# A change to a kernel

A Trainium2 kernel in raw Bass. Each change is traced through the code before it is run; then its result is given, and at the end why.

## The inputs

From the reference program:

~~~python
kernel_name = 'mk_gnn_resnorm_d2_gnn_r16_2f83c0'
~~~

The reference program's inputs, by name, type and shape:

~~~text
x: float32 [2500, 128]
src: int32 [82500]
dst: int32 [82500]
edge_attr_100: float32 [82500, 100]
edge_weight: float32 [82500]
L0_gnn_mlp_w1: float32 [6, 100, 128]
L0_gnn_mlp_b1: float32 [6, 128]
L0_gnn_mlp_w2: float32 [6, 128, 128]
L0_gnn_mlp_b2: float32 [6, 128]
L0_gnn_conv_w1: float32 [6, 128, 128]
L0_gnn_conv_w2: float32 [6, 128, 128]
L0_gnn_conv_b2: float32 [6, 128]
L0_gnn_lin_w: float32 [6, 128, 128]
L0_gnn_lin_b: float32 [6, 128]
L1_gnn_W1: float32 [3, 128, 128]
L1_gnn_b1: float32 [3, 128]
L1_gnn_W2: float32 [3, 128, 128]
L1_gnn_b2: float32 [3, 128]
L1_gnn_eps: float32 [3]
~~~

## The kernel

This version passes the check below. Parts that the changes do not touch are left out, as marked.

~~~python
import concourse.bass as bass
from concourse import mybir
from contextlib import ExitStack
import math
P = 128
N = 2500
E = 82500
F = 128
G = 100
L0 = 6
L1 = 3
TPG = 4
GE = TPG * P
M = 3
U = 168
J = U // M
BLK = 125
BLOCKS = -(-N // BLK)
NP_GROUPS = J
NQ_GROUPS = J * (M - 1)
REAL = -(-E // GE)
PT = NP_GROUPS * TPG
RT = PT - BLOCKS
QT = -(-E // P) - RT
assert QT <= NQ_GROUPS * TPG
AS, RS = 4, 7
assert J * (M - 1) % RS == 0 and U % AS == 0 and J % 2 == 0
BG = -(-REAL // L0)
BT = BG * TPG
NG = BG * L0
EP = NG * GE
FAR = 4096
REC = 104
EACH = -(-E // P)
CLEARS, REC_LOADS, REC_RING = 13, 4, 3
REC_STARTS = [c * RT // REC_LOADS for c in range(REC_LOADS + 1)]
REC_MAX = -(-RT // REC_LOADS)
CLEAR_PARTS = 16
KEEP = 4
COL_LOCAL, COL_DST, COL_CUT = 101, 102, 103
WIN, PWIN = 32, 128
KMAX = N // WIN + 1
FILL_CHUNK, FILL_FIRST = 4, 14
CH = 512
NCH = -(-N // CH)
NP = NCH * CH
START_MAX = N
NCOL = N + WIN
AGG = N + PWIN
NB = NP // P
PAD = 2 * TPG
AHEAD = NCH
LEAD = 4
PRIME = 4
EARLY_STEP = [72, 120, 159]
EARLY = len(EARLY_STEP)
ADD_LAG = 6
COUNT_MAX = 255
LOW = P
RANK_BLOCKS = 2
RANK_CHUNKS = [(b, min(b + RANK_BLOCKS, BLOCKS)) for b in range(0, BLOCKS, RANK_BLOCKS)]
CUTOFF = 10.0
LN2 = math.log(2.0)
XCLAMP = 40.0
LOG_MAX = 50.0
LN_EPS = 1e-5
EW_W1, EW_W2, EW_N = 0, F, 2 * F
ONES_ROW = 96
# ... lines 69 to 71 left out
def count_steps():
    bounds, steps = [1] + EARLY_STEP, []
    for first, end in zip(bounds, EARLY_STEP):
        steps += [first + 3 + 5 * j + t for j in range((end - first - 5) // 5) for t in range(TPG)]
    return steps[:BT]
COUNT_STEP = count_steps()
assert len(COUNT_STEP) == BT
def use_of(u):
    return u // M * (M - 1) + u % M - 1
def group_of(use):
    return use // (M - 1) * M + use % (M - 1) + 1
def added_before(step):
    return sum(not permuted(u) for u in range(step - ADD_LAG))
def gathers_of(g):
    return max(0, min(TPG, QT - g * TPG))
def permuted(u):
    return u % M == 0
def gnn_program(nc, xT_d, srcc_d, dst_d, plan_d, ew_d, attr_d, rec_d, edge_w_d, b2_d, first_w_d, node_w_d, gin_w_d,
                ident_d, iota_d, out_d):
    f32, i32, bf16, i16 = mybir.dt.float32, mybir.dt.int32, mybir.dt.bfloat16, mybir.dt.int16
    ACT, ALU, AX = mybir.ActivationFunctionType, mybir.AluOpType, mybir.AxisListType
    RMAX = bass.bass_isa.ReduceOp.max
    perm_d = nc.dram_tensor("permuted", [PT * P, REC], f32, kind="Internal").ap()
    attrp_d = nc.dram_tensor("attr_permuted", [NP_GROUPS, G1, GE], f32, kind="Internal").ap()
    select_d = nc.dram_tensor("src_select", [NP_GROUPS, P, GE], f32, kind="Internal").ap()
    table_d = [nc.dram_tensor(f"node_table{i}", [NP, F], f32, kind="Internal").ap() for i in range(2)]
    with ExitStack() as ctx:
        def sb(name, shape, dt=f32):
            return ctx.enter_context(nc.sbuf_tensor(name, shape, dt))
        def psum(name, n):
            return [ctx.enter_context(nc.psum_tensor(f"{name}{i}", [P, 512], f32)) for i in range(n)]
        def sem(name):
            return ctx.enter_context(nc.semaphore(name))
        def slot_sems(name, n=M):
            return [sem(f"{name}{i}") for i in range(n)]
        hT = sb("hT", [P, NP])
        aggT = sb("aggT", [P, AGG])
        ident_lane = sb("ident_lane", [P, P + 1])
        ident, lane = ident_lane[:, 0:P], ident_lane[:, P:P + 1]
        mean_mat = sb("mean_mat", [P, P])
        ones_row = sb("ones_row", [1, P])
        iota = sb("iota", [P, NB * WIN + 1], i16)
# ... lines 114 to 151 left out
        TABLES, ALL = (4 * TPG + 5) * NG, (NB + 1) * NCOL // 2
        ends, ends_all = (t.rearrange("p (a g) -> p a g", a=2) for t in (ends, ends_all))
        def after(start, n):
            return scratch[:, start:start + n], start + n
# ... lines 156 to 168 left out
        tile_i, at = after(at, RT)
        slot_i, tile_i = slot_i.bitcast(i32), tile_i.bitcast(i32)
        assert at <= ALL
        rec = rec.rearrange("p (s t r) -> p s t r", s=REC_RING, r=REC)
        size_up, size_tiles, pos_i = size_up.bitcast(i32), size_tiles.bitcast(i32), pos_i.bitcast(i32)
        hi_mid = sb("hi_mid", [P, 2, NP], bf16)
        table = hi_mid[:, :, :].rearrange("p a n -> p (a n)").bitcast(f32)
        bucket = table[:, 0:BLOCKS * RT // 2].bitcast(bf16)
        src_low = sb("src_low", [P, NG * TPG], i16)
        src_pair = sb("src_pair", [P, NG * TPG], i16)
        low_hot = sb("low_hot", [P, 2, LOW], bf16)
        pair_hot = sb("pair_hot", [P, 2, NB * WIN], bf16)
        upper = low_hot[:, 0, :]
        dst_hot = sb("dst_hot", [P, 2, TPG, WIN], bf16)
        ones_mat = sb("ones_mat", [P, P], bf16)
        still = sb("still", [P, 1], bf16)
        rel_count = sb("rel_count", [P, BT])
        low_count = sb("low_count", [P, BT])
        pair_count = sb("pair_count", [P, BT])
        each_src = sb("each_src", [P, 1], i32)
        each_rel = sb("each_rel", [P, 1])
        most_edges = sb("most_edges", [P, NCH + 1])
        most_edges_i = sb("most_edges_i", [P, 1], i32)
        buffers = sb("buffers", [P, AS + 2, GE])
        attr = buffers[0:G1, 0:AS]
        select = buffers[:, AS:AS + 2]
        xT = buffers[:, 0:NCH, :].rearrange("p c n -> p (c n)")
        spare = buffers[:, :, :].rearrange("p c n -> p (c n)")
        above, spare_at = spare[:, 0:(BLOCKS + 1) * RT // 2].bitcast(bf16), (BLOCKS + 1) * RT // 2
        tile_after = spare[:, 0:PT * (BLOCKS - 1) // 2].bitcast(bf16)
# ... lines 199 to 202 left out
        pends_all = spare[:, 5 * GE:5 * GE + 2 * PT]
        rows = sb("rows", [P, RS, GE])
        stage = rows[:, 0:NCH, :]
        plan = rows[:, NCH, 0:NG + EARLY]
        pbase_f = rows[:, NCH, GE - PT:GE]
        pends = rows[:, NCH + 1, 0:2 * PT]
        assert NG + EARLY + PT <= GE and 2 * PT <= GE and RS >= NCH + 2
        win_now = sb("win_now", [P, WIN])
        pwin_now = sb("pwin_now", [P, PWIN])
        xc = sb("xc", [P, 2, GE])
        first_w = xc[:, 1, 0:F]
        ex_msg = sb("ex_msg", [P, 4, GE])
        ex, msg = ex_msg[:, 0:2, :], ex_msg[:, 2:4, :]
        stage_one, step_one = ex[:, 0, :], ex[:, 1, :]
        hid = sb("hid", [P, 3, GE])
        lg = msg
        picked = hid[:, 2, :]
        kept_attr = [ex[:, 0, :], ex[:, 1, :], buffers[:, 0, :], buffers[:, 1, :]]
        kept_select = [msg[:, 0, :], msg[:, 1, :], buffers[:, 2, :], buffers[:, 3, :]]
        read_back = hid[:, :, 0:TPG * REC].rearrange("p b (j r) -> p b j r", r=REC)
        hot = sb("hot", [P, (M - 1) * TPG, WIN])
        phot = sb("phot", [P, TPG, PWIN])
        in_window = phot[:, :, :].rearrange("p t w -> p (t w)")[:, 0:3 * BT].rearrange("p (j q) -> p j q", j=3)
        lo = ex_msg[:, :, :].rearrange("p b n -> p (b n)").bitcast(bf16)[:, 0:NP]
        hi, mid, lo = parts = [hi_mid[:, 0, :], hi_mid[:, 1, :], lo]
        ps_h, ps_w, (ps_a, ps_g) = (psum(name, 2) for name in ("ps_h", "ps_w", "ps_a"))
        ps_turn = [ps_a, ps_g]
        ps_rank = ps_h + ps_w + ps_turn
        ps_pair = ctx.enter_context(nc.psum_tensor("ps_pair", [P, 1024], f32))
        ps_t = [ps_pair[:, 0:512], ps_pair[:, 512:1024]]
        ps_c = ps_pair[:, 0:(NB + 1) * WIN]
        ps_dev = [t[:, :] for t in ps_h] + ps_t
        dst_in, first_in, plan_in, consts_in, consts_set = (sem(s) for s in
            ("dst_in", "first_in", "plan_in", "consts_in", "consts_set"))
        pre, ends_set, bases_set = sem("pre"), sem("ends_set"), sem("bases_set")
        ends_reduced, cosine_done, ready = sem("ends_reduced"), sem("cosine_done"), sem("ready")
        length_set, rec_in, perm_clear = sem("length_set"), slot_sems("rec_in", REC_LOADS), sem("perm_clear")
        buckets_set, rank_sum, rank_used = sem("buckets_set"), sem("rank_sum"), sem("rank_used")
        rec_set, pends_set, pends_reduced = (sem(s) for s in ("rec_set", "pends_set", "pends_reduced"))
        scattered = slot_sems("scattered", REC_RING)
        perm_in, perm_turned, perm_kept, perm_stored = (slot_sems("perm_in", 3), sem("perm_turned"), sem("perm_kept"),
                                                        slot_sems("perm_stored", KEEP))
        select_set, kept_clear = sem("select_set"), sem("kept_clear")
        edge_w_in, node_w_in, gin_w_in = sem("edge_w_in"), sem("node_w_in"), sem("gin_w_in")
        primed, seed_kept, seeded = sem("primed"), sem("seed_kept"), slot_sems("seeded")
        gin_w_free = sem("gin_w_free")
        b1_set, cb2_set, eps1_set = sem("b1_set"), sem("cb2_set"), sem("eps1_set")
        table_in = sem("table_in")
        early_set, counts_clear = sem("early_set"), sem("counts_clear")
        attr_in, rows_in = slot_sems("attr_in", AS), slot_sems("rows_in", RS)
        select_in, node_rows_in = slot_sems("select_in", 2), sem("node_rows_in")
        src_in = sem("src_in")
        mm1_done, log_done, ssp_done = (slot_sems(s) for s in ("mm1_", "log_", "ssp_"))
        mm2_done, msg_done, agg_done, add_done = (slot_sems(s) for s in
                                                            ("mm2_", "msg_", "agg_", "add_"))
        exp_done = sem("exp_done")
        hot_equal, hot_done = sem("hot_equal"), sem("hot_done")
        select_done, picked_done = sem("select_done"), sem("picked_done")
        part_added = slot_sems("part_added", TPG - 1)
        win_set, count_slices = sem("win_set"), sem("count_slices")
        shift_set = sem("shift_set")
# ... lines 264 to 284 left out
        def load_starts(engine, starts, first, most):
            return nc.values_load_multi_w_load_instructions(starts[0:1, bass.ds(first, TPG)], engines=(engine,),
                                                            min_val=0, max_val=most,
                                                            skip_runtime_bounds_check_because="clamped where written")[1]
        def load_start(engine, starts, at, most):
            return nc.values_load_multi_w_load_instructions(starts[0:1, bass.ds(at, 1)], engines=(engine,),
                                                            min_val=0, max_val=most,
                                                            skip_runtime_bounds_check_because="clamped where written")[1][0]
        def load_passes(eng):
            eng.wait_ge(ready, 1)
            return eng.value_load(passes[0:1, 0:1], min_val=1, max_val=KMAX)
        def load_each_passes(eng):
            return eng.value_load(each_passes[0:1, 0:1], min_val=1, max_val=KMAX)
        class Steps:
            def __init__(self, eng, sem):
                self.eng, self.sem, self.n = eng, sem, 0
            def did(self, op):
                op.then_inc(self.sem, 1)
                self.n += 1
            def sync(self):
                self.eng.wait_ge(self.sem, self.n)
        class Uses:
            def __init__(self, eng, n):
                self.eng, self.n, self.regs = eng, n, {}
            def ready(self, *uses):
                for u in uses:
                    self.value(u)
                return self
            def reg(self, each, index, scale=1):
                key = (each, index, scale)
                if key not in self.regs:
                    self.regs[key] = self.eng.snap((self.n * each + index) * scale)
                return self.regs[key]
            def value(self, u):
                return self.reg(J, u // M + 1 + PRIME)
            def wait(self, sems, u):
                self.eng.wait_ge(sems[u % M], self.value(u))
            def wait_part(self, t, u):
                self.eng.wait_ge(part_added[t], self.value(u))
            def wait_step(self, sem, u):
                self.eng.wait_ge(sem, self.reg(U, u + 1))
            def wait_permuted(self, sem, u):
                self.eng.wait_ge(sem, self.value(u))
            def wait_count(self, sem, j):
                self.eng.wait_ge(sem, self.reg(BG, j + 2))
            def wait_attr(self, u):
                self.eng.wait_ge(attr_in[u % AS], self.reg(U // AS, u // AS + 1, 16))
            def wait_select(self, u):
                self.eng.wait_ge(select_in[u // M % 2], self.reg(J // 2, u // M // 2 + 1, 16))
        def wait_rows(eng, done, u):
            use = use_of(u)
            absent = [sum(TPG - gathers_of(a) for a in range(J * (M - 1)) if a % RS == use % RS and a <= b) * 16
                      for b in (J * (M - 1), use)]
            each = J * (M - 1) // RS * TPG * 16
            landed = (use // RS + 1) * (TPG * 16) - absent[1]
            eng.wait_ge(rows_in[use % RS], eng.snap(done * (each - absent[0]) + landed))
        def tiles_at(i):
            return [q for q in range(BT) if COUNT_STEP[q] == i]
        def counted_until(step):
            return sum(at < step for at in COUNT_STEP) // TPG
        def wait_scattered(eng, c):
            eng.wait_ge(scattered[c % REC_RING], sum(REC_STARTS[d + 1] - REC_STARTS[d] for d in range(c % REC_RING, c + 1, REC_RING)) * 16)
        def nodes_in(c):
            return min(CH, N - c * CH)
        def col(t, c):
            return t[:, c * CH:(c + 1) * CH]
        def load_early(eng, c, least=0):
            return eng.value_load(early_now[0:1, c:c + 1], min_val=least, max_val=EARLY)
        def load_most_edges(eng):
            eng.wait_ge(counts_ready, 1)
            return eng.value_load(most_edges_i[0:1, 0:1], min_val=0, max_val=COUNT_MAX + 1)
        block = ctx.enter_context(nc.Block())
        @block.sync
        def _(sp):
# ... lines 359 to 365 left out
            def edge_weights(layer):
                sp.dma_start(edge_w[:, :], edge_w_d[bass.ds(layer, 1)].rearrange("a p t -> (a p) t")
                             ).then_inc(edge_w_in, 16)
                sp.dma_start(b2_row[:, :], b2_d[bass.ds(layer, 1)].rearrange("a p t -> (a p) t")
                             ).then_inc(edge_w_in, 16)
# ... lines 371 to 374 left out
            for c in range(CLEARS):
                sp.dma_start(zeros[:, c, :], aggT[:, 0:PT * REC // CLEARS]).then_inc(perm_clear, 16)
            for c in range(REC_LOADS):
                first, end = REC_STARTS[c], REC_STARTS[c + 1]
                if c >= REC_RING:
                    wait_scattered(sp, c - REC_RING)
                sp.dma_start(rec[:, c % REC_RING, 0:end - first, :], rec_d[:, first:end, :]).then_inc(rec_in[c], 16)
            for c in range(REC_LOADS - REC_RING, REC_LOADS):
                wait_scattered(sp, c)
            groups = perm_d.rearrange("(g p j) r -> g p j r", j=TPG, p=P)
            def store_turned(g):
                sp.wait_ge(perm_kept, g + 1)
                sp.dma_start(attrp_d[g], kept_attr[g % KEEP][0:G1, :]).then_inc(perm_stored[g % KEEP], 16)
                sp.dma_start(select_d[g], kept_select[g % KEEP]).then_inc(perm_stored[g % KEEP], 16)
            for g in range(NP_GROUPS):
                if g >= 3:
                    sp.wait_ge(perm_turned, g - 2)
                sp.dma_start(read_back[:, g % 3], groups[g]).then_inc(perm_in[g % 3], 16)
                if g >= 3:
                    store_turned(g - 3)
            for g in range(NP_GROUPS - 3, NP_GROUPS):
                store_turned(g)
            for b in range(KEEP):
                sp.wait_ge(perm_stored[b], len(range(b, NP_GROUPS, KEEP)) * 32)
            K = load_passes(sp)
            def node_rows(half, rows_stored, rows_used):
                sp.wait_ge(table_in, rows_stored)
                sp.wait_ge(mm2_done[(U - 1) % M], rows_used)
                sp.dma_start(table.rearrange("p (b f) -> p b f", f=F), table_blocks[half]).then_inc(node_rows_in, 16)
            def edge_loads(layer):
# ... lines 405 to 443 left out
        def _(pool):
# ... lines 445 to 456 left out
            for c in range(REC_LOADS):
                pool.wait_ge(rec_set, c + 2)
                pool.sem_inc(gate, 1)
                for t in range(REC_STARTS[c], REC_STARTS[c + 1]):
                    pool.indirect_dma_start(
                        out=perm_d[:, :], out_offset=bass.IndirectOffsetOnAxis(ap=pos_i[:, t:t + 1], axis=0),
                        in_=rec[:, c % REC_RING, t - REC_STARTS[c], :], in_offset=None).then_inc(scattered[c % REC_RING], 16)
            pool.wait_ge(bases_set, 1)
            pool.memset(buffers[:, 0:2, :], 0.0).then_inc(kept_clear, 1)
            for c in range(REC_LOADS - REC_RING, REC_LOADS):
                wait_scattered(pool, c)
            for c in range(CLEAR_PARTS):
                pool.memset(scratch[:, c * ALL // CLEAR_PARTS:(c + 1) * ALL // CLEAR_PARTS], 0.0).then_inc(counts_clear, 1)
            def gather_group(g, use, table):
                for t in range(gathers_of(g)):
                    pool.indirect_dma_start(
                        out=rows[:, use % RS, t * F:(t + 1) * F], out_offset=None, in_=table[:, :],
                        in_offset=bass.IndirectOffsetOnAxis(ap=src_all[:, g * TPG + t:g * TPG + t + 1], axis=0),
                    ).then_inc(rows_in[use % RS], 16)
            pool.wait_ge(table_in, 16 * NCH)
            pool.sem_inc(gate, 1)
            for use in range(AHEAD):
                gather_group(use, use, table_d[0])
            pool.wait_ge(pends_set, 1)
            pool.partition_all_reduce(pends_all, pends, P, RMAX).then_inc(pends_reduced, 1)
            K = load_passes(pool)
            def gather(layer, half, pair):
                pool.wait_ge(table_in, layer * (16 * NCH) + 16 * NCH)
                pool.sem_inc(gate, 1)
                with pool.Fori(0, K) as k:
                    uses = Uses(pool, layer * K + k)
                    def gather_uses(first, last):
                        for use in range(first, last):
                            uses.wait(msg_done, group_of(use - RS))
                            pool.sem_inc(gate, 1)
                            gather_group(use, use, table_d[half])
                    if half == 0:
                        with pool.If(pair + k > 0):
                            gather_uses(0, AHEAD)
                        gather_uses(AHEAD, U - J)
                    else:
                        gather_uses(0, U - J)
# ... lines 499 to 518 left out
        def _(pe):
# ... lines 520 to 523 left out
            def project(d, c, m, copied):
                pe.wait_ge(proj_copied, copied)
                for j in range(CH // P):
                    mm = pe.matmul(ps_t[d % 2][:, j * P:(j + 1) * P], hT[:, c * CH + j * P:c * CH + (j + 1) * P],
                                   m, start=True, stop=True)
                mm.then_inc(proj_done, 1)
            pe.wait_ge(first_in, 32)
            for c in range(NCH):
                project(c, c, first_w, c + 1)
            pe.wait_ge(consts_in, 16 * 3)
            pe.wait_ge(consts_set, 8)
            pe.wait_ge(buckets_set, 1)
            for i in range(2 * len(RANK_CHUNKS)):
                first, end = RANK_CHUNKS[i % len(RANK_CHUNKS)]
                if i >= len(ps_rank):
                    pe.wait_ge(rank_used, i + 1 - len(ps_rank))
                pe.matmul(ps_rank[i % len(ps_rank)][:, 0:(end - first) * RT],
                          ones_mat[:, :] if i < len(RANK_CHUNKS) else upper, bucket[:, first * RT:end * RT],
                          start=True, stop=True).then_inc(rank_sum, 1)
            pe.wait_ge(rank_used, 2 * len(RANK_CHUNKS))
            for g in range(NP_GROUPS):
                pe.wait_ge(perm_in[g % 3], (g // 3 + 1) * 16)
                if g >= 2:
                    pe.wait_ge(perm_kept, g - 1)
                for t in range(TPG):
                    pe.matmul(ps_h[g % 2][0:REC, t * P:(t + 1) * P], read_back[:, g % 3, t, :], ident,
                              start=True, stop=True)
                pe.wait_ge(select_set, g + 1)
                for t in range(TPG):
                    mm = pe.matmul(ps_w[g % 2][:, t * P:(t + 1) * P], xc[:, g % 2, t * P:(t + 1) * P], ident,
                                   start=True, stop=True)
                mm.then_inc(perm_turned, 1)
            pe.wait_ge(perm_kept, NP_GROUPS)
            K = load_passes(pe)
            def select_rows(uses, u, layer):
                starts = load_starts(mybir.EngineType.PE, block_i, u // M * TPG + PAD, (BLOCKS - 1) * F)
                uses.wait_select(u)
                if u == 0:
                    pe.wait_ge(node_rows_in, layer * 16 + 16)
                uses.wait_permuted(picked_done, u - M)
                for t in range(TPG):
                    mm = pe.matmul(ps_g[:, t * F:(t + 1) * F], select[:, u // M % 2, t * P:(t + 1) * P],
                                   table[:, bass.ds(starts[t], F)], start=True, stop=True)
                mm.then_inc(select_done, 1)
            def second_product(uses, u, layer):
                if permuted(u):
                    select_rows(uses, u, layer)
                uses.wait(ssp_done, u)
                uses.wait(seeded, u)
                for t in range(TPG):
                    mm = pe.matmul(ps_w[u % 2][:, t * F:(t + 1) * F], hid[:, u % 2, t * P:(t + 1) * P],
                                   edge_w[:, EW_W2:EW_W2 + F], start=False, stop=(t == TPG - 1), skip_group_check=True)
                mm.then_inc(mm2_done[u % M], 1)
            def aggregate(uses, u):
                uses.wait(msg_done, u)
# ... lines 579 to 581 left out
                for t in range(TPG):
# ... lines 583 to 585 left out
                    else:
                        mm = pe.matmul(ps_a[:, 0:WIN], msg[:, u % 2, t * F:(t + 1) * F], hot[:, (u % M - 1) * TPG + t, :],
                                       start=(t == 0), stop=(t == TPG - 1))
                mm.then_inc(agg_done[u % M], 1)
            def count_tile(uses, q):
                j, t = q // TPG, q % TPG
                uses.wait_count(tile_hot[t], j)
                if t == 0:
                    uses.wait_count(count_added, j - 1)
                for first in range(0, NB * WIN, 512):
                    end = min(first + 512, NB * WIN)
                    pe.matmul(ps_c[:, first:end], low_hot[:, q % 2, :], pair_hot[:, q % 2, first:end],
                              start=(t == 0), stop=(t == TPG - 1), skip_group_check=True)
                pe.matmul(ps_c[t * WIN:(t + 1) * WIN, NB * WIN:(NB + 1) * WIN], ones_mat[:, 0:WIN], dst_hot[:, j % 2, t, :],
                          start=False, stop=(t == TPG - 1), skip_group_check=True).then_inc(tile_counted[t], 1)
            def chunk_prod1(start, done):
                pe.wait_ge(proj_copied, done + (NCH + 1))
                pe.matmul(ps_t[0], node_w[:, NW_CW2:NW_CW2 + F], aggT[:, bass.ds(start, CH)],
                          start=True, stop=True).then_inc(n_prod1, 1)
            def chunk_prod2(done):
                pe.wait_ge(n_ssp, done)
                pe.matmul(ps_t[1], node_w[:, NW_LIN:NW_LIN + F], step_one, start=True, stop=True
                          ).then_inc(n_prod2, 1)
            def chunk_project(done):
                pe.wait_ge(h_done, done)
                for j in range(CH // P):
                    mm = pe.matmul(ps_t[0][:, j * P:(j + 1) * P], step_one[:, j * P:(j + 1) * P],
                                   node_w[:, NW_NEXT:NW_NEXT + F], start=True, stop=True)
                mm.then_inc(proj_done, 1)
            def prime(layer):
                pe.wait_ge(edge_w_in, layer * 32 + 32)
                pe.wait_ge(b1_set, layer + 1)
                pe.wait_ge(h_kept, layer * NCH + 1)
                for j in range(2):
                    for t in range(TPG):
                        mm = pe.matmul(ps_w[j][:, t * F:(t + 1) * F], ones_row[:, :], b2_row[:, :], start=(t == 0),
                                       stop=(t == TPG - 1), skip_group_check=True)
                mm.then_inc(primed, 1)
            def keep_turning(n):
                for i in range(n):
                    pe.matmul(ps_g[:, 0:GE], ones_mat[:, :], still[:, :].broadcast_to([P, GE]), start=True, stop=True)
# ... lines 627 to 692 left out
            def centre(r, c):
                pe.wait_ge(h_done, (r * L1 + L0) * NCH - (NCH - 1 - c) * r)
                if c >= len(ps_dev):
                    pe.wait_ge(ln_done, r * NCH + c + 1 - len(ps_dev))
                pe.matmul(ps_dev[c % len(ps_dev)], centring, col(hT, c), start=True, stop=False)
                pe.matmul(ps_dev[c % len(ps_dev)], centring, col(xT, c), start=False, stop=True).then_inc(ln_dev, 1)
            def variance(r, c):
                pe.wait_ge(ln_sq, r * NCH + c + 1)
                if r:
                    pe.wait_ge(h_done, (r * L1 + L0) * NCH)
                if c >= 2:
                    pe.wait_ge(ln_done, r * NCH + c - 1)
                pe.matmul(ps_w[c % 2][:, :], mean_mat[:, :], lg[:, c % 2, :], start=True, stop=True).then_inc(ln_var, 1)
            def sum_counts(c):
                if c >= 2:
                    pe.wait_ge(total_seen, c - 1)
                pe.matmul(ps_turn[c % 2][:, 0:nodes_in(c)], ones_mat[:, :], counts[:, NB, c * CH:c * CH + nodes_in(c)],
                          start=True, stop=True).then_inc(total_summed, 1)
            def layer_norm(r):
                centre(r, 0)
                centre(r, 1)
                if r == 0:
                    sum_counts(0)
                    sum_counts(1)
                for c in range(NCH):
                    variance(r, c)
                    for n in ((2, 3), (4,))[c] if r == 0 and c < 2 else ():
                        sum_counts(n)
                    if c + 2 < NCH:
                        centre(r, c + 2)
# ... lines 723 to 726 left out
            def gin_prod1(g, c):
                pe.wait_ge(z_done, g * NCH + c + 1)
                if c >= 2:
                    pe.wait_ge(n_act, (g + L0) * NCH + c - 1)
                pe.matmul(ps_h[c % 2][:, :], gin_w[:, GW_W1:GW_W1 + F], xc[:, c % 2, :],
                          start=True, stop=True).then_inc(n_prod1, 1)
            def gin_prod2(g, c):
                pe.wait_ge(n_act, (g + L0) * NCH + c + 1)
                if c >= 2:
                    pe.wait_ge(h_done, (g + L0) * NCH + c - 1)
                pe.matmul(ps_w[c % 2][:, :], gin_w[:, GW_W2:GW_W2 + F], hid[:, c % 2, :],
                          start=True, stop=True).then_inc(n_prod2, 1)
            def turn(g, c):
                if c >= 2 or not isinstance(g, int):
                    pe.wait_ge(staged, g * NCH + c - 1)
                for j in range(CH // P):
                    mm = pe.matmul(ps_turn[c % 2][:, j * P:(j + 1) * P], hT[:, c * CH + j * P:c * CH + (j + 1) * P],
                                   ident[:, :], start=True, stop=True)
                mm.then_inc(turned, 1)
            def sums(g, c, r, blocks):
                for b in blocks:
                    first, last = (r, b) == (0, 0), (r, b) == (2, NB - 1)
                    if c == 0 and b % (CH // P) == 0:
                        pe.wait_ge((hi_done, mid_done, lo_done)[r], g * NCH + b // (CH // P) + 1)
                    if first:
                        pe.wait_ge(agg_in, g * NCH + c + 1)
                    mm = pe.matmul(ps_t[c % 2][:, 0:nodes_in(c)], parts[r][:, b * P:(b + 1) * P],
                                   counts[:, b, c * CH:c * CH + nodes_in(c)], start=first, stop=last)
                    if last:
                        mm.then_inc(agg_sum, 1)
            most = load_most_edges(pe)
            with pe.If(most > COUNT_MAX):
# ... lines 759 to 807 left out
            for c in range(NCH):
# ... lines 809 to 811 left out
                for j in range(CH // P):
                    mm = pe.matmul(ps_turn[c % 2][:, j * P:(j + 1) * P], hT[:, c * CH + j * P:c * CH + (j + 1) * P],
                                   ident[:, :], start=True, stop=True)
                mm.then_inc(out_prod, 1)
        @block.scalar
        def _(act):
# ... lines 818 to 821 left out
            def store(rows_of_chunk, c, copies, half):
                def to(table):
                    act.wait_ge(proj_copied, copies + 2)
                    act.dma_start(table_rows[table][bass.ds(c, 1)].rearrange("c p j f -> (c p) j f"),
                                  rows_of_chunk.rearrange("p (j f) -> p j f", f=F)).then_inc(table_in, 16)
                if isinstance(half, int):
                    to(half)
                else:
                    with act.If(half > 0):
                        to(1)
                    with act.Else():
                        to(0)
            def project(table, d, c, half):
                act.wait_ge(proj_done, table * NCH + d + 1)
                act.copy(stage[:, c, :], ps_t[d % 2]).then_inc(proj_copied, 1)
                store(stage[:, c, :], c, table * NCH + d + 1, half)
# ... lines 838 to 845 left out
            for g in range(NP_GROUPS):
                act.wait_ge(perm_turned, g + 1)
                if g >= KEEP:
                    act.wait_ge(perm_stored[g % KEEP], g // KEEP * 32)
                act.copy(kept_attr[g % KEEP][0:REC, :], ps_h[g % 2][0:REC, :])
                act.copy(kept_select[g % KEEP], ps_w[g % 2][:, :]).then_inc(perm_kept, 1)
            K = load_passes(act)
            def chunk_softplus(done):
                act.wait_ge(n_clamp, done)
                act.activation(step_one, step_one, ACT.Exp).then_inc(n_exp, 1)
                act.wait_ge(n_exp, done)
                act.activation(step_one, step_one, ACT.Ln, bias=half_col[:, :], scale=0.5).then_inc(n_act, 1)
            def chunk_store(c, done, half):
                act.wait_ge(proj_done, done + NCH)
                act.wait_ge(table_in, (done + (NCH - 1)) * 16)
                act.copy(stage_one, ps_t[0]).then_inc(proj_copied, 1)
                store(stage_one, c, done + NCH, half)
            def keep_picked(uses, v):
                uses.wait_permuted(select_done, v)
                uses.wait(msg_done, v - M)
                act.copy(picked, ps_g[:, :]).then_inc(picked_done, 1)
            def seed(uses, v):
                uses.wait(msg_done, v - 2)
                act.copy(ps_w[v % 2][:, :].rearrange("p (t f) -> p t f", f=F),
                         seed_rows[:, :].unsqueeze(1).broadcast_to([P, TPG, F])).then_inc(seeded[v % M], 1)
            def late_chunks(layer, first, next_half):
                for c in range(first, NCH + 2):
                    if c < NCH:
                        act.wait_ge(n_clamp, layer * NCH + c + 1)
                        act.activation(xc[:, c % 2, :], xc[:, c % 2, :], ACT.Exp).then_inc(n_exp, 1)
                        act.wait_ge(n_exp, layer * NCH + c + 1)
                        act.activation(lg[:, c % 2, :], xc[:, c % 2, :], ACT.Ln, bias=half_col[:, :], scale=0.5
                                       ).then_inc(n_act, 1)
                    if c >= first + 2:
                        project(layer + 1, c - 2, c - 2, next_half)
            act.wait_ge(early_set, 1)
            with act.Fori(0, L0) as layer:
                next_half = act.snap((layer + 1) & 1)
                act.wait_ge(primed, layer + 1)
                act.copy(seed_rows[:, :], ps_w[0][:, 0:F]).then_inc(seed_kept, 1)
                act.wait_ge(seed_kept, layer + 1)
                with act.Fori(0, K) as k:
                    uses = Uses(act, layer * K + k)
                    uses.ready(-1, -5)
                    for u in range(U):
# ... lines 891 to 899 left out
                        uses.wait(mm1_done, u)
                        act.activation(xc[:, u % 2, :], ps_h[u % 2][:, :], ACT.Exp).then_inc(exp_done, 1)
                        uses.wait_step(exp_done, u)
                        act.activation(xc[:, u % 2, :], xc[:, u % 2, :], ACT.Ln, bias=half_col[:, :]
# ... lines 904 to 939 left out
            def gin_relu(g, c):
                act.wait_ge(n_prod1, (g + L0) * NCH + c + 1)
                if c >= 2:
                    act.wait_ge(n_prod2, (g + L0) * NCH + c - 1)
                act.activation(hid[:, c % 2, :], ps_h[c % 2][:, :], ACT.Relu,
                               bias=gin_w[:, GW_B1:GW_B1 + 1]).then_inc(n_act, 1)
            def keep_turned(g, c):
                act.wait_ge(turned, g * NCH + c + 1)
                if not isinstance(g, int):
                    act.wait_ge(lo_done, g * NCH + c + 1 - NCH)
                act.copy(stage[:, c, :], ps_turn[c % 2][:, :]).then_inc(staged, 1)
# ... lines 951 to 1002 left out
        def _(dve):
# ... lines 1004 to 1021 left out
            def prepare_edge_weights(layer):
                dve.wait_ge(edge_w_in, layer * 32 + 32)
                b1 = edge_w[ONES_ROW:ONES_ROW + 1, EW_W1:EW_W1 + F]
                dve.tensor_scalar(b1, b1, -LN2, None, ALU.add).then_inc(b1_set, 1)
            dve.wait_ge(src_in, 16)
            dve.wait_ge(consts_in, 16 * 3)
            by_block = [P, BLOCKS, RT]
            above3 = above.rearrange("p (b t) -> p b t", t=RT)
            bucket3 = bucket.rearrange("p (b t) -> p b t", t=RT)
            running3 = running.rearrange("p (b t) -> p b t", t=RT)
            dve.tensor_scalar(limits, iota[:, 0:BLOCKS + 1], float(BLK), None, ALU.mult)
            dve.tensor_scalar(upper, iota[:, 0:P], lane, None, ALU.is_le)
            steps.did(dve.tensor_copy(src_f, src_all[:, QT:QT + RT]))
            steps.sync()
            steps.did(dve.tensor_tensor(above3, src_f.unsqueeze(1).broadcast_to([P, BLOCKS + 1, RT]),
                                        limits.unsqueeze(2).broadcast_to([P, BLOCKS + 1, RT]), ALU.is_ge))
            steps.sync()
            dve.tensor_tensor(bucket3, above3[:, 0:BLOCKS, :], above3[:, 1:BLOCKS + 1, :], ALU.subtract
                              ).then_inc(buckets_set, 1)
            steps.did(dve.tensor_reduce(block_f, above3[:, 1:BLOCKS, :].rearrange("p b t -> p t b"), AX.X, ALU.add))
            dve.tensor_scalar(cut[:, :], len_raw, 0.0, CUTOFF, ALU.max, ALU.min).then_inc(length_set, 1)
            steps.did(dve.tensor_scalar(len_mask, len_raw, 0.0, None, ALU.is_ge))
            steps.sync()
            steps.did(dve.scalar_tensor_tensor(out=len_raw, in0=len_raw, scalar=CUTOFF, in1=len_mask,
                                               op0=ALU.is_le, op1=ALU.mult))
# ... lines 1047 to 1146 left out
            steps.did(dve.tensor_scalar(span_s[:, :], span_i[:, :], WIN.bit_length() - 1, None, ALU.arith_shift_right))
            steps.did(dve.tensor_reduce(slack[:, :], plan[:, 0:NG], AX.X, ALU.min))
            steps.sync()
            steps.did(dve.scalar_tensor_tensor(out=sorted_dst[:, :], in0=slack[:, :], scalar=0.0, in1=sorted_dst[:, :],
                                               op0=ALU.is_ge, op1=ALU.mult))
            steps.did(dve.tensor_tensor(grouped, grouped, base_f[:, :].unsqueeze(2).broadcast_to([P, NG, TPG]),
                                        ALU.subtract))
            prepare_edge_weights(0)
            steps.sync()
            dve.sem_inc(bases_set, 1)
            dst_read, cut_read = pends[:, 0:PT], pcut[:, :]
            for g in range(NP_GROUPS):
                dve.wait_ge(perm_in[g % 3], (g // 3 + 1) * 16)
                if g >= 2:
                    dve.wait_ge(perm_turned, g - 1)
                dve.tensor_copy(dst_read[:, g * TPG:(g + 1) * TPG], read_back[:, g % 3, :, COL_DST])
                dve.tensor_copy(cut_read[:, g * TPG:(g + 1) * TPG], read_back[:, g % 3, :, COL_CUT])
                for t in range(TPG):
                    op = dve.tensor_scalar(xc[:, g % 2, t * P:(t + 1) * P], iota[:, 0:P],
                                           read_back[:, g % 3, t, COL_LOCAL:COL_LOCAL + 1], None, ALU.is_equal)
                op.then_inc(select_set, 1)
            dve.wait_ge(select_set, NP_GROUPS)
            steps.did(dve.tensor_scalar(pbase_f, dst_read, -1.0, float(FAR), ALU.mult, ALU.add))
            steps.sync()
            dve.scalar_tensor_tensor(out=pends[:, PT:2 * PT], in0=dst_read, scalar=0.0, in1=pbase_f,
                                     op0=ALU.is_gt, op1=ALU.mult).then_inc(pends_set, 1)
            dve.wait_ge(pends_reduced, 1)
            steps.did(dve.tensor_scalar(pbase_f, pends_all[:, PT:2 * PT], -1.0, float(FAR - 1), ALU.mult, ALU.add))
            steps.did(dve.tensor_tensor(pends_all[:, PT:2 * PT], pends_all[:, 0:PT], pends_all[:, PT:2 * PT], ALU.add))
            steps.sync()
            steps.did(dve.scalar_tensor_tensor(out=prel[:, :], in0=dst_read, scalar=-1.0, in1=pbase_f,
                                               op0=ALU.add, op1=ALU.subtract))
            steps.did(dve.tensor_copy(pbase_kept, pbase_f[96:128, :]))
# ... lines 1180 to 1197 left out
            K = load_passes(dve)
            def windows_of(t, first, tiles):
                return (win_now[:, :].unsqueeze(1).broadcast_to([P, tiles, WIN]),
                        t[:, first:first + tiles].unsqueeze(2).broadcast_to([P, tiles, WIN]))
            def match(u):
                if permuted(u):
                    first = u % U // M * TPG
                    for t in range(TPG):
                        dve.tensor_scalar(phot[:, t, :], pwin_now[:, :], prel[:, first + t:first + t + 1],
                                          pcut[:, first + t:first + t + 1], ALU.is_equal, ALU.mult)
                elif u % M == 1:
                    win, dst = windows_of(rel, use_of(u % U) * TPG, (M - 1) * TPG)
                    dve.tensor_tensor(hot[:, :, :], win, dst, ALU.is_equal).then_inc(hot_equal, 1)
            def weigh(uses, u):
                uses.wait_permuted(hot_equal, u)
                dve.tensor_tensor(hot[:, :, :], hot[:, :, :], windows_of(cut, use_of(u % U) * TPG, (M - 1) * TPG)[1],
                                  ALU.mult).then_inc(hot_done, 1)
# ... lines 1215 to 1231 left out
            def message(uses, turn, u):
                match(u)
                uses.wait(mm2_done, u)
                if permuted(u):
                    uses.wait_permuted(picked_done, u)
                    gathered = picked
                else:
                    wait_rows(dve, turn, u)
                    gathered = rows[:, use_of(u) % RS, :]
                dve.tensor_tensor(msg[:, u % 2, :], ps_w[u % 2][:, :], gathered, ALU.mult).then_inc(msg_done[u % M], 1)
                if u % M == 1:
                    weigh(uses, u)
            def clear_shift(layer):
                dve.memset(shift[:, :], 0.0).then_inc(shift_set, 1)
            def window_starts(turn):
                dve.tensor_scalar(win_now[:, :], iota[:, 0:WIN], shift[:, :], None, ALU.add).then_inc(win_set, 1)
                dve.tensor_scalar(pshift[:, :], shift[:, :], float(PWIN // WIN), None, ALU.mult).then_inc(win_set, 1)
                dve.tensor_scalar(base_i[:, LEAD:LEAD + NG], base_f[64:96, :], shift[64:96, :], float(START_MAX), ALU.add, ALU.min
                                  ).then_inc(win_set, 1)
                dve.wait_ge(win_set, turn * 6 + 3)
                dve.tensor_scalar(pwin_now[:, :], iota[:, 0:PWIN], pshift[:, :], None, ALU.add).then_inc(win_set, 1)
                dve.tensor_scalar(pbase_i[:, PAD:PAD + PT], pbase_kept, pshift[96:128, :], float(START_MAX), ALU.add,
                                  ALU.min).then_inc(win_set, 1)
                dve.tensor_scalar(shift[:, :], shift[:, :], float(WIN), None, ALU.add).then_inc(win_set, 1)
            def window_ready(turn):
                dve.wait_ge(win_set, turn * 6 + 6)
# ... lines 1258 to 1273 left out
            def count_hot(uses, q):
                before = q - 2
                uses.wait_count(tile_counted[before % TPG], before // TPG)
                if q % TPG == 0:
                    win, dst = windows_of(rel_count, q, TPG)
                    dve.tensor_tensor(dst_hot[:, q // TPG % 2, :, :], win, dst, ALU.is_equal)
                dve.tensor_scalar(low_hot[:, q % 2, :], iota[:, 0:LOW], low_count[:, q:q + 1], None, ALU.is_equal)
                dve.tensor_scalar(pair_hot[:, q % 2, :], iota[:, 1:NB * WIN + 1], pair_count[:, q:q + 1], None,
                                  ALU.is_equal).then_inc(tile_hot[q % TPG], 1)
            def add_counts(uses, j, b):
                start = load_start(mybir.EngineType.DVE, base_i, b * BG + (j + LEAD), START_MAX)
                window = counts[:, :, bass.ds(start, WIN)]
                uses.wait_count(tile_counted[TPG - 1], j)
                uses.wait_count(count_added, j - 1)
                dve.tensor_tensor(window, window, ps_c.rearrange("p (b w) -> p b w", w=WIN), ALU.add
                                  ).then_inc(count_added, 1)
            def chunk_clamp(done):
                dve.wait_ge(n_prod1, done)
                dve.tensor_scalar(step_one, ps_t[0], node_w[:, NW_CB2:NW_CB2 + 1], XCLAMP, ALU.add, ALU.min
                                  ).then_inc(n_clamp, 1)
            def chunk_ssp(done):
                dve.wait_ge(n_act, done)
                dve.scalar_tensor_tensor(out=step_one, in0=ps_t[0], scalar=cb2_ln2[:, :],
                                         in1=step_one, op0=ALU.add, op1=ALU.max).then_inc(n_ssp, 1)
            def chunk_h(start, done):
                dve.wait_ge(n_prod2, done)
                dve.wait_ge(h_kept, done)
                for out, signal in ((step_one, h_done), (hT[:, bass.ds(start, CH)], h_kept)):
                    dve.scalar_tensor_tensor(out=out, in0=ps_t[1], scalar=node_w[:, NW_LB:NW_LB + 1],
                                             in1=hT[:, bass.ds(start, CH)], op0=ALU.add, op1=ALU.add
                                             ).then_inc(signal, 1)
            def after_edges(layer):
                with dve.If(layer < L0 - 1):
                    prepare_edge_weights(layer + 1)
# ... lines 1308 to 1382 left out
            def layer_norm(r):
                for d in range(NCH):
# ... lines 1385 to 1395 left out
                    dve.tensor_tensor(col(hT, d), ps_dev[d % len(ps_dev)], step, ALU.mult).then_inc(ln_done, 1)
            dve.tensor_tensor(centring, ident, mean_mat[:, :], ALU.subtract).then_inc(centring_set, 1)
            for c in range(NCH):
                dve.wait_ge(total_summed, c + 1)
# ... lines 1400 to 1407 left out
            def set_eps1(g):
                dve.wait_ge(gin_w_in, g * 16 + 16)
                dve.tensor_scalar(eps1[:, :], gin_w[:, GW_EPS:GW_EPS + 1], 1.0, None, ALU.add).then_inc(eps1_set, 1)
            def gin_z(g, c):
                dve.wait_ge(eps1_set, g + 1)
                dve.wait_ge(agg_in, g * NCH + c + 3)
                if c >= 2:
                    dve.wait_ge(n_prod1, (g + L0) * NCH + c - 1)
                dve.scalar_tensor_tensor(out=xc[:, c % 2, :], in0=col(hT, c), scalar=eps1[:, :],
                                         in1=col(aggT, c), op0=ALU.mult, op1=ALU.add).then_inc(z_done, 1)
            def gin_h(g, c):
                dve.wait_ge(n_prod2, (g + L0) * NCH + c + 1)
                dve.tensor_scalar(col(hT, c), ps_w[c % 2][:, :], gin_w[:, GW_B2:GW_B2 + 1], None, ALU.add
                                  ).then_inc(h_done, 1)
# ... lines 1422 to 1470 left out
def kernel(x, src, dst, edge_attr_100, edge_weight, L0_gnn_mlp_w1, L0_gnn_mlp_b1, L0_gnn_mlp_w2, L0_gnn_mlp_b2,
# ... lines 1472 to 1476 left out
    def arr(a):
        return np.asarray(a)
    def padded(a, n, value=0):
        return np.concatenate([a, np.full((n - a.shape[0],) + a.shape[1:], value, a.dtype)])
    def by_column(a):
        return np.ascontiguousarray(a.reshape(NG * TPG, P).T)
# ... lines 1483 to 1511 left out
    ident = np.concatenate([np.eye(P, dtype=np.float32), np.arange(P, dtype=np.float32)[:, None]], axis=1)
    iota = np.ascontiguousarray(np.broadcast_to(np.arange(NB * WIN + 1, dtype=np.int16), (P, NB * WIN + 1)))
    nc = bacc.Bacc("TRN2", target_bir_lowering=False, num_devices=1)
    arrays, args = {}, []
    for name, a in (("xT", xT), ("src", src_c), ("dst", dst_c), ("plan", plan), ("edge_len", ew_c), ("attr", attr), ("rec", rec),
# ... lines 1517 to 1519 left out
        args.append(nc.dram_tensor(f"in_{name}", a.shape, mybir.dt.from_np(a.dtype), kind="ExternalInput").ap())
    out = nc.dram_tensor("out", (N, F), mybir.dt.float32, kind="ExternalOutput").ap()
# ... lines 1522 to 1524 left out
~~~

## The check

Each version is built for the chip and then run in the instruction-level simulator with its race detector on. The run must end, and the outputs must be finite and agree with the reference within bounds. A version can fail by a data race, a semaphore race, a deadlock, NaN or inf, wrong values, a read of memory that it has not written, or a refusal by the build. The simulator fills memory that was never written with NaN and refuses most reads of bytes that still belong to an earlier tile.

## Change 1, to the kernel above

~~~diff
--- before.py
+++ after.py
@@ -37,6 +37,7 @@
 REC_MAX = -(-RT // REC_LOADS)
 CLEAR_PARTS = 16
 KEEP = 4
+READ = 5
 COL_LOCAL, COL_DST, COL_CUT = 101, 102, 103
 WIN, PWIN = 32, 128
 KMAX = N // WIN + 1
@@ -178,7 +179,7 @@
         src_pair = sb("src_pair", [P, NG * TPG], i16)
         low_hot = sb("low_hot", [P, 2, LOW], bf16)
         pair_hot = sb("pair_hot", [P, 2, NB * WIN], bf16)
-        upper = low_hot[:, 0, :]
+        upper, ident_16 = low_hot[:, 0, :], low_hot[:, 1, :]
         dst_hot = sb("dst_hot", [P, 2, TPG, WIN], bf16)
         ones_mat = sb("ones_mat", [P, P], bf16)
         still = sb("still", [P, 1], bf16)
@@ -219,7 +220,9 @@
         picked = hid[:, 2, :]
         kept_attr = [ex[:, 0, :], ex[:, 1, :], buffers[:, 0, :], buffers[:, 1, :]]
         kept_select = [msg[:, 0, :], msg[:, 1, :], buffers[:, 2, :], buffers[:, 3, :]]
-        read_back = hid[:, :, 0:TPG * REC].rearrange("p b (j r) -> p b j r", r=REC)
+        read_back = [t[:, 0:TPG * REC].rearrange("p (j r) -> p j r", r=REC)
+                     for t in (hid[:, 0, :], hid[:, 1, :], hid[:, 2, :], buffers[:, 4, :], buffers[:, 5, :])]
+        select_hot = xc[:, :, :].rearrange("p b n -> p (b n)").bitcast(bf16).rearrange("p (b n) -> p b n", b=2)[:, :, 0:GE]
         hot = sb("hot", [P, (M - 1) * TPG, WIN])
         phot = sb("phot", [P, TPG, PWIN])
         in_window = phot[:, :, :].rearrange("p t w -> p (t w)")[:, 0:3 * BT].rearrange("p (j q) -> p j q", j=3)
@@ -240,7 +243,7 @@
         buckets_set, rank_sum, rank_used = sem("buckets_set"), sem("rank_sum"), sem("rank_used")
         rec_set, pends_set, pends_reduced = (sem(s) for s in ("rec_set", "pends_set", "pends_reduced"))
         scattered = slot_sems("scattered", REC_RING)
-        perm_in, perm_turned, perm_kept, perm_stored = (slot_sems("perm_in", 3), sem("perm_turned"), sem("perm_kept"),
+        perm_in, perm_turned, perm_kept, perm_stored = (slot_sems("perm_in", READ), sem("perm_turned"), sem("perm_kept"),
                                                         slot_sems("perm_stored", KEEP))
         select_set, kept_clear = sem("select_set"), sem("kept_clear")
         edge_w_in, node_w_in, gin_w_in = sem("edge_w_in"), sem("node_w_in"), sem("gin_w_in")
@@ -386,10 +389,11 @@
                 sp.wait_ge(perm_kept, g + 1)
                 sp.dma_start(attrp_d[g], kept_attr[g % KEEP][0:G1, :]).then_inc(perm_stored[g % KEEP], 16)
                 sp.dma_start(select_d[g], kept_select[g % KEEP]).then_inc(perm_stored[g % KEEP], 16)
+            sp.wait_ge(bases_set, 1)
             for g in range(NP_GROUPS):
-                if g >= 3:
-                    sp.wait_ge(perm_turned, g - 2)
-                sp.dma_start(read_back[:, g % 3], groups[g]).then_inc(perm_in[g % 3], 16)
+                if g >= READ:
+                    sp.wait_ge(perm_turned, g - READ + 1)
+                sp.dma_start(read_back[g % READ], groups[g]).then_inc(perm_in[g % READ], 16)
                 if g >= 3:
                     store_turned(g - 3)
             for g in range(NP_GROUPS - 3, NP_GROUPS):
@@ -478,6 +482,7 @@
             for use in range(AHEAD):
                 gather_group(use, use, table_d[0])
             pool.wait_ge(pends_set, 1)
+            pool.wait_ge(perm_turned, NP_GROUPS - NP_GROUPS % READ)
             pool.partition_all_reduce(pends_all, pends, P, RMAX).then_inc(pends_reduced, 1)
             K = load_passes(pool)
             def gather(layer, half, pair):
@@ -542,15 +547,15 @@
                           start=True, stop=True).then_inc(rank_sum, 1)
             pe.wait_ge(rank_used, 2 * len(RANK_CHUNKS))
             for g in range(NP_GROUPS):
-                pe.wait_ge(perm_in[g % 3], (g // 3 + 1) * 16)
+                pe.wait_ge(perm_in[g % READ], (g // READ + 1) * 16)
                 if g >= 2:
                     pe.wait_ge(perm_kept, g - 1)
                 for t in range(TPG):
-                    pe.matmul(ps_h[g % 2][0:REC, t * P:(t + 1) * P], read_back[:, g % 3, t, :], ident,
+                    pe.matmul(ps_h[g % 2][0:REC, t * P:(t + 1) * P], read_back[g % READ][:, t, :], ident,
                               start=True, stop=True)
                 pe.wait_ge(select_set, g + 1)
                 for t in range(TPG):
-                    mm = pe.matmul(ps_w[g % 2][:, t * P:(t + 1) * P], xc[:, g % 2, t * P:(t + 1) * P], ident,
+                    mm = pe.matmul(ps_w[g % 2][:, t * P:(t + 1) * P], select_hot[:, g % 2, t * P:(t + 1) * P], ident_16,
                                    start=True, stop=True)
                 mm.then_inc(perm_turned, 1)
             pe.wait_ge(perm_kept, NP_GROUPS)
@@ -1031,6 +1036,7 @@
             running3 = running.rearrange("p (b t) -> p b t", t=RT)
             dve.tensor_scalar(limits, iota[:, 0:BLOCKS + 1], float(BLK), None, ALU.mult)
             dve.tensor_scalar(upper, iota[:, 0:P], lane, None, ALU.is_le)
+            dve.tensor_copy(ident_16, ident)
             steps.did(dve.tensor_copy(src_f, src_all[:, QT:QT + RT]))
             steps.sync()
             steps.did(dve.tensor_tensor(above3, src_f.unsqueeze(1).broadcast_to([P, BLOCKS + 1, RT]),
@@ -1156,14 +1162,14 @@
             dve.sem_inc(bases_set, 1)
             dst_read, cut_read = pends[:, 0:PT], pcut[:, :]
             for g in range(NP_GROUPS):
-                dve.wait_ge(perm_in[g % 3], (g // 3 + 1) * 16)
+                dve.wait_ge(perm_in[g % READ], (g // READ + 1) * 16)
                 if g >= 2:
                     dve.wait_ge(perm_turned, g - 1)
-                dve.tensor_copy(dst_read[:, g * TPG:(g + 1) * TPG], read_back[:, g % 3, :, COL_DST])
-                dve.tensor_copy(cut_read[:, g * TPG:(g + 1) * TPG], read_back[:, g % 3, :, COL_CUT])
+                dve.tensor_copy(dst_read[:, g * TPG:(g + 1) * TPG], read_back[g % READ][:, :, COL_DST])
+                dve.tensor_copy(cut_read[:, g * TPG:(g + 1) * TPG], read_back[g % READ][:, :, COL_CUT])
                 for t in range(TPG):
-                    op = dve.tensor_scalar(xc[:, g % 2, t * P:(t + 1) * P], iota[:, 0:P],
-                                           read_back[:, g % 3, t, COL_LOCAL:COL_LOCAL + 1], None, ALU.is_equal)
+                    op = dve.tensor_scalar(select_hot[:, g % 2, t * P:(t + 1) * P], iota[:, 0:P],
+                                           read_back[g % READ][:, t, COL_LOCAL:COL_LOCAL + 1], None, ALU.is_equal)
                 op.then_inc(select_set, 1)
             dve.wait_ge(select_set, NP_GROUPS)
             steps.did(dve.tensor_scalar(pbase_f, dst_read, -1.0, float(FAR), ALU.mult, ALU.add))
~~~

### Trace

1. The hunks, in order.
- `READ = 5` is a new constant.
- `ident_16 = low_hot[:, 1, :]` names bf16 slot 1, 128 columns.
- `read_back` becomes five views of 416 fp32 columns: hid 0, 1, 2 and buffers 4, 5.
- `select_hot` is a bf16 view of `xc`.
- `perm_in` grows from 3 to 5 semaphores.
- SP gains `sp.wait_ge(bases_set, 1)` and a five-deep ring.
- Pool gains `pool.wait_ge(perm_turned, NP_GROUPS - NP_GROUPS % READ)` before the all-reduce.
- PE reads the new ring, and its select product takes `select_hot` and `ident_16`.
- DVE gains `dve.tensor_copy(ident_16, ident)`, and its group loop uses the new names.

2. Constants. J = 168/3 = 56, so NP_GROUPS = 56, PT = 224, BLOCKS = 20 and RT = 204. 56 % 5 = 1, so Pool waits for 55. TPG*REC = 416, which fits in GE = 512. Nothing is allocated in SBUF, because all the new names are views.

3. Ring of five, SP side. Groups 0 to 4 are loaded with no turned wait. Group 5 goes to slot 0 after `perm_turned >= 1`, which is group 0 turned. Group 30, slot 0, waits for 26, so group 25 is done. Group 55, slot 0, waits for 51, so group 50 is done. Each time the previous owner, g-5, has given increment g-4. Does that cover DVE's reads too? DVE's `select_set` increment comes from its last read of group g, and PE waits for `select_set >= g + 1` before the matmuls that end in `perm_turned`. The overwrite is ordered after both readers.

4. Semaphore `perm_in`. Slot g % 5 is waited for at (g//5+1)*16: group 4 wants 16 on slot 4, group 5 wants 32 on slot 0, group 55 wants 192 on slot 0. Slot 0 has groups 0, 5, ..., 55, twelve loads, 192. Can two loads on one semaphore be in flight? Group 5 is issued only after group 0 is turned, and PE had waited for its full 16. The Trainium skill's warning in "DMA: Bandwidth & Descriptors" about two in-flight DMAs filling one count therefore does not bite.

5. Does `bases_set` before the ring make a cycle? DVE gives it after `prepare_edge_weights(0)`, which needs `edge_w_in`. In the old code SP waited at g = 3 for `perm_turned >= 1`, which needs `select_set`, and that DVE instruction stands after `bases_set`. So nothing needed for `bases_set` was issued later than g = 2, and read-back loads 0 to 2 feed only `perm_in`, which DVE waits for after `bases_set`. The record loads and scatter waits stand before the new wait. Pool takes `bases_set` after issuing its scatters. No cycle.

6. Are buffers 4 and 5 free at that time? `above` covers 21*204/2 = 2142 columns and `tile_after` 224*19/2 = 2128, both running into slot 4 (from 2048). Some spare views are left out (lines 199 to 202). DVE's `steps.sync()` waits on the last step's increment before `dve.sem_inc(bases_set, 1)`, so the sequencer-only increment does not run ahead of those steps. The printed users of `above` are DVE instructions. Pool's `memset(buffers[:, 0:2, :])` touches slots 0 and 1 only. ACT's kept copies use slots 0 to 3. Both are disjoint from 4 and 5. `xT` covers slots 0 to 4, but its printed read is in `centre`, after the edge layers. The left-out lines do not show every spare reader.

7. `pends_all` is `spare[:, 2560:3008]`, inside slot 5, over `read_back[4]` (2560 to 2976). Could the all-reduce overwrite a group being read? Slot 4 of the ring holds groups 4, 9, ..., 54. `perm_turned >= 55` means group 54 is turned. DVE's reads of 54 are covered by `pends_set`, given after `dve.wait_ge(select_set, NP_GROUPS)`. The next load for that slot would be group 59, which does not exist. Group 55 uses hid 0. Closed by the new Pool wait.

8. Can that Pool wait hang? PE reaches 55 through `perm_in` (SP), `select_set` (DVE) and `perm_kept` (ACT). SP's loop needs `perm_turned` and `perm_kept`. ACT at group 4 waits for `perm_stored[0] >= 32`, given by SP's store at iteration g = 3, issued after `perm_kept >= 1`. At ACT group 55 the store of 51 is issued in SP iteration 54, which needs `perm_turned >= 50` and `perm_kept >= 52`. None of those needs Pool's all-reduce. The first AHEAD gathers are issued before it. It drains.

9. `select_hot` layout. `xc` is 1024 fp32 columns, so 2048 bf16, split into two of 1024 with the first 512 taken. Slot 0 is bytes 0 to 1023, slot 1 bytes 2048 to 3071. They do not overlap. DVE group g >= 2 waits for `perm_turned >= g - 1`, which is group g-2 turned, the slot's last reader. Slot 1 lies over `first_w`, whose last read is PE's early projection. PE reads `buckets_set` and the perm groups after it, but DVE's first write to slot 1 is group 1. Does an order exist? That write waits for `perm_in`, behind `bases_set`, and DVE had consumed rank matmuls that PE issued after the projections; "TensorE: Matmul & The Clock Gate" states that matmuls complete in program order. The rank result feeds the scatters that precede read-back, so the order holds.

10. Precision and legality. 0, 1 and the identity are exact in bf16; each output is one product plus zeros in fp32, so the turned select matrix is unchanged. Both operands are bf16, output `ps_w` fp32, 128 columns per t, four in one 2 KiB bank; each `start=True` write stands alone. DVE takes int16 `iota`, an fp32 [P, 1] scalar and a bf16 output, as `low_hot` in `count_hot`; "VectorE: DVE Perf Modes" allows a scalar at its own dtype. The full 128 rows and columns of both operands are written, so no stale byte is multiplied.

11. Who writes `ident_16` before PE reads it? `dve.tensor_copy(ident_16, ident)` stands after `dve.wait_ge(consts_in, 16 * 3)`, so `ident` is loaded. Its neighbours write `upper` (slot 0) and `src_f`, disjoint. The following `steps.sync()` and the later `buckets_set` increment are on the same in-order engine, and PE waits for `buckets_set` before the rank products.

12. Who overwrites it? `count_hot` with odd q writes `low_hot[:, 1, :]`. q = 1 has COUNT_STEP 5, inside the edge loop, after DVE's messages waited for `mm2_done`. Those PE products stand after `pe.wait_ge(perm_kept, NP_GROUPS)`, so group 55 has finished reading. The callers are partly left out, but the step number and PE order settle it.

13. Later users of slots 4 and 5. `select_in` loads come after SP waited for all `perm_stored` counts and `load_passes`. All stores imply all 56 kept and turned; `ready` follows DVE's pends work. `node_rows` uses `table`, untouched. The mm1 exponentials overwrite `xc` only after PE's later product.

14. Semaphore count. The printed declarations add up to about 100 before this change, with lines 264 to 284 left out; the change adds two more.

15. Remaining indexing. `read_back[g % READ]` is [P, 4, 104], matching `groups[g]`; column 102 or 103 gives [P, 4], matching the four destination columns. All 3-D uses were converted in SP, PE and DVE.

16. Weighing. No fault was found. The riskiest new access is the all-reduce's write over the fifth read-back slot, closed by `pool.wait_ge(perm_turned, NP_GROUPS - NP_GROUPS % READ)`; next is the early load into buffers 4 and 5, closed by `sp.wait_ge(bases_set, 1)`, with the left-out spare views as the remaining doubt. The forecast is that the version passes.

Verdict before the run: it passes the check (chance of passing: 88 in 100).

### Result

The version passed the check. It also gave the right result on a Trainium2 chip.

## Why change 1 passed

A near version failed with a data race:

~~~text
RaceCondition: Single-core race (core 0)
WRITE(buffers) without proper synchronization with prior op READ(buffers) which is PE instruction #473, but this WRITE is only synchronized with PE instructions through #472.
Prior Instruction I-5898 :  PE Matmult wait:S[perm_kept]>=53 out=[dt.float32@ps_h0_set:[[512, 104], [1, 128]]] in=[dt.float32@ident_lane_set:[[129, 128], [1, 128]], dt.float32@buffers_set+2560:[[3072, 128], [1, 104]]] start_tensor_calc=True stop_tensor_calc=True tile_size=(128, 128) tile_position=(0, 0) 
[cut]
~~~

From that version to this one:

~~~diff
--- before.py
+++ after.py
@@ -483,4 +483,5 @@
                 gather_group(use, use, table_d[0])
             pool.wait_ge(pends_set, 1)
+            pool.wait_ge(perm_turned, NP_GROUPS - NP_GROUPS % READ)
             pool.partition_all_reduce(pends_all, pends, P, RMAX).then_inc(pends_reduced, 1)
             K = load_passes(pool)
~~~

The easiest place to break was Pool's `partition_all_reduce(pends_all, pends, P, RMAX)`. `pends_all` is `spare[:, 5 * GE:5 * GE + 2 * PT]`, columns 2560 to 3007. The fifth ring slot, `buffers[:, 5, :]`, holds its 416 read-back columns from 2560. Its last group is 54.

`pends_set` covers DVE's reads only. DVE's last wait on PE, at g = 55, is `perm_turned >= 54`, which proves group 53 turned. PE may still be reading group 54. The added wait asks for 56 - 56 % 5 = 55, which is group 54 turned. Matmuls complete in program order (a skill page), and `perm_turned` is raised by a group's last matmul, so all reads of slot 5 are over.

The near version lacks exactly that line. Its message names PE #473, reading `buffers_set+2560` after `wait:S[perm_kept]>=53`. That is g - 1 = 53, so the first matmul of group 54. The write was ordered only through PE #472. The writing instruction is cut from the message; it is likely the all-reduce, since the one differing line stands directly before it. The deciding rule, that a write needs an order after every engine's reads, shows in the message; the semaphore values come from the code. The chip run of the passing version gave the right result; the near version on a chip is not run.

The trace in hindsight. The forecast was right. Step 7 decided it: it placed `pends_all` over the fifth read-back slot, took DVE's reads as covered by `pends_set`, and closed PE's reads of group 54 with the new Pool wait. Step 8 showed that the wait can be met. Step 6 rested partly on left-out spare views, step 12 on partly left-out callers of `count_hot`, and step 14 on left-out semaphore lines. The pass settles these doubts for the simulator's check, and the right result on the chip agrees.

To carry over. When a ring gains slots in memory that a later step overwrites, find the last group in each such slot and check that the writer waits for every engine that reads it, since another reader may trail one reader's signal by a group.
